# A change to a kernel

A Trainium2 kernel in Tile for eight cores. Each change is traced through the code before it is run; then its result is given, and at the end why.

## The inputs

From the reference program:

~~~python
kernel_name = 'mk_xattn_seq_d1_seqx_r2_b31990'
~~~

The reference program's inputs, by name, type and shape, before any split over the cores:

~~~text
x: bfloat16 [4, 2048, 512]
ctx_768: bfloat16 [4, 77, 384]
L0_xattn_W_text: bfloat16 [512, 512]
L0_xattn_b_text: bfloat16 [512]
L0_xattn_W_audio: bfloat16 [384, 512]
L0_xattn_b_audio: bfloat16 [512]
L0_xattn_W_out: bfloat16 [512, 512]
L0_xattn_b_out: bfloat16 [512]
L0_xattn_g1: bfloat16 [512]
L0_xattn_beta1: bfloat16 [512]
L0_xattn_g2: bfloat16 [512]
L0_xattn_beta2: bfloat16 [512]
L0_xattn_g_out: bfloat16 [512]
L0_xattn_beta_out: bfloat16 [512]
~~~

## The kernel

This version passes the check below.

~~~python
import numpy as np
from concourse import mybir
from concourse.libnrt import get_dma_mask_from_physical, PhysicalAddress
from concourse.replica_groups import logical_to_physical_core_id
ET = mybir.EngineType
ALU = mybir.AluOpType
ACTF = mybir.ActivationFunctionType
AX = mybir.AxisListType
BF = mybir.dt.bfloat16
F32 = mybir.dt.float32
XP = [(0, 1), (1, 1), (2, 2), (4, 2), (6, 2)]
NT = 8
HALVES = range(2)
S = 77
EPS = 1e-5
SCALE = float(1.0 / np.sqrt(np.float32(512)))
GROUPS = [[(1, 2, 3), (4, 5, 6, 7)]] * 4 + [[(1, 2, 3, 4, 5, 6, 7)]] * 4
ORDER = """
warm_mm_512:P warm_mm_512:P warm_mm_256:P warm_mm_256:P ctxT_mm:P warm_mm_512:P ctxT_ev:A xT_mm_0:P vba_mm:P aT_0:P
vba_ev:A aT_1:P xT_ev_0:A aT_2:P warm_mm_256:P warm_mm_256:P vvT:D vr_mm:P mu:P t_mm01_0:P vr_ev:D d:D gg:G
t_mm23_0:P dsq:A m0:G xT_mm_1:P tT_ev_0:D b2:P q:P xT_ev_1:A var:P rk1:A sq_0:D t_mm01_1:P rk2:A b3:D mc:D b4:G
sa_0:P vs_mm:P vw_mm_0:P va_0:D vs_ev:A t_mm23_1:P r1a_0:A gbb:D m:D sc_0:P r1b_0:A c:P tT_ev_1:A vw_mm_1:P u_0:D
cr:D xT_mm_2:P sq_1:A s2_0:D vw_mm_2:P mx_0:D b5:P xT_ev_2:D ex_0:A vw_mm_3:P b6:D xT_mm_3:P b7:D vw_ev:D dg_0:A
eq_0:G eT_mm_0:P sc_1:P eT_ev_0:A res_0:P xT_ev_3:A va_1:D h_mm_0:P r1a_1:A t_mm01_2:P bn_0:D r1b_1:A t_mm23_2:P
ag_0:D s2_1:D t_mm01_3:P r2a_0:G tT_ev_2:A mx_1:D r2b_0:G y1h0_0:D xT_mm_4:P ex_1:A t_mm23_3:P sq_2:D yah0_0:A
dg_1:D eT_mm_1:P y1h1_0:D sc_2:P y2h0_0:G eT_ev_1:A res_1:P eq_1:A xT_ev_4:D tT_ev_3:A h_mm_1:P va_2:D xT_mm_5:P
yah1_0:D r1a_2:A bn_1:D t_mm01_4:P y2h1_0:G r1b_2:A sq_3:A s2_2:D t_mm23_4:P ag_1:D mx_2:D r2a_1:A y1_1:D sc_3:P
ex_2:A r2b_1:A dg_2:A eT_mm_2:P va_3:D xT_mm_6:P ya_1:D tT_ev_4:A res_2:P eT_ev_2:D y2_1:D r1a_3:A h_mm_2:P sq_4:A
xT_ev_5:D bn_2:D eq_2:A r1b_3:A sc_4:P xT_ev_6:A s2_3:D t_mm01_5:P ag_2:D mx_3:D r2a_2:A va_4:D ex_3:A t_mm23_5:P
y1_2:D r1a_4:A r2b_2:A eT_mm_3:P xT_mm_7:P eq_3:A dg_3:D r1b_4:A eT_ev_3:A ya_2:D tT_ev_5:A res_3:P s2_4:D h_mm_3:P
y2_2:D t_mm01_6:P sq_5:A mx_4:D bn_3:D ex_4:A sc_5:P ag_3:D dg_4:A eT_mm_4:P t_mm23_6:P y1_3:D r2a_3:A eT_ev_4:A
r2b_3:A res_4:P xT_ev_7:A va_5:D h_mm_4:P ya_3:D eq_4:A r1a_5:A y2_3:D t_mm01_7:P tT_ev_6:A bn_4:D t_mm23_7:P
r1b_5:A sq_6:A s2_5:D ag_4:D mx_5:D r2a_4:A y1_4:D sc_6:P ex_5:A r2b_4:A dg_5:A eT_mm_5:P va_6:D ya_4:D eq_5:A
r1a_6:A res_5:P eT_ev_5:D y2_4:D r1b_6:A h_mm_5:P tT_ev_7:A s2_6:D bn_5:D sq_7:A ag_5:D mx_6:D sc_7:P r2a_5:A y1_5:D
ex_6:A r2b_5:A dg_6:A va_7:D eT_mm_6:P ya_5:D r1a_7:A eT_ev_6:D res_6:P eq_6:A y2_5:D r1b_7:A h_mm_6:P s2_7:D bn_6:D
ag_6:D mx_7:D r2a_6:A y1_6:D ex_7:A r2b_6:A dg_7:A eT_mm_7:P ya_6:D eT_ev_7:A res_7:P y2_6:D h_mm_7:P eq_7:D bn_7:D
ag_7:D y1_7:D r2a_7:A r2b_7:A ya_7:D y2_7:D
""".split()
def input_shard_spec():
    return {
        "x": (("core_a", "core_b"), "hbm", None),
        "ctx_768": (("core_a", "core_b"), None, None),
    }
def kernel(tc, ins, outs):
    nc = tc.nc
    out = outs[0]
    xv = ins["x"][:, :, :].rearrange("a (p j) d -> p (a j) d", p=128)
    ov = out[:, :, :].rearrange("b (h p j) d -> p (b h) j d", h=2, p=128)
    def vec(name):
        return ins["L0_xattn_" + name]
    with (
        tc.sbuf_pool(name="const", bufs=1) as cp,
        tc.sbuf_pool(name="work", bufs=NT) as wp,
        tc.psum_pool(name="ps_x", bufs=2) as ps_x,
        tc.psum_pool(name="ps_t", bufs=2) as ps_t,
        tc.psum_pool(name="ps_s", bufs=2) as ps_s,
        tc.psum_pool(name="ps_h", bufs=2) as ps_h,
        tc.manual_schedule(engines={ET.PE, ET.Activation, ET.DVE, ET.Pool, ET.SP}),
    ):
        ident = cp.tile([128, 128], BF, name="ident")
        nc.vector.memset(ident[:], 1.0)
        nc.gpsimd.affine_select(ident[:], ident[:], pattern=[[-1, 128]], base=0, channel_multiplier=1, compare_op=ALU.is_equal, fill=0.0)
        warm = cp.tile([128, 512], BF, name="warm")
        nc.vector.memset(warm[:], 0.0)
        inv = cp.tile([128, 128], BF, name="inv")
        nc.vector.memset(inv[:], 1.0 / 512)
        ones = cp.tile([128, 128], BF, name="ones")
        nc.vector.memset(ones[:], 1.0)
        epst = cp.tile([128, 1], F32, name="epst")
        nc.vector.memset(epst[:], EPS)
        mhalf = cp.tile([128, 1], F32, name="mhalf")
        nc.vector.memset(mhalf[:], -0.5)
        m = cp.tile([128, 4, 80], BF, name="m")
        nc.vector.memset(m[:, :, 77:78], 1.0 / 512)
        nc.vector.memset(m[:, :, 78:79], -1.0 / 512)
        bmx = cp.tile([128, S], BF, name="bmx")
        ctx = cp.tile([S, 384], BF, name="ctx")
        wa = [cp.tile([128, 512], BF, name=f"wa{c}") for c in range(3)]
        wt = [cp.tile([128, 2, 512], BF, name=f"wt{c}") for c in range(2)]
        wo = cp.tile([128, 4, 512], BF, name="wo")
        vba = cp.tile([4, 128], BF, name="vba")
        vr = cp.tile([12, 128], BF, name="vr")
        vs = cp.tile([4, 128], BF, name="vs")
        bo = cp.tile([S, 512], BF, name="bo")
        gob = cp.tile([128, 2, 512], BF, name="gob")
        xp = [cp.tile([128, n, 512], BF, name=f"x{i}") for i, (_, n) in enumerate(XP)]
        def load_x(i):
            j, n = XP[i]
            nc.sync.dma_start(out=xp[i][:], in_=xv[:, j : j + n, :])
        def rows(name):
            return vec(name)[:].rearrange("(c p) -> c p", c=4)
        nc.sync.dma_start(out=ctx[:], in_=ins["ctx_768"][0, :, :])
        load_x(0)
        for c in range(3):
            nc.sync.dma_start(out=wa[c][:], in_=vec("W_audio")[c * 128 : (c + 1) * 128, :])
        for c in range(2):
            nc.sync.dma_start(out=wt[c][:], in_=vec("W_text")[c * 256 : (c + 1) * 256, :].rearrange("(c p) h -> p c h", p=128))
        load_x(1)
        nc.sync.dma_start(out=wo[:], in_=vec("W_out")[:, :].rearrange("(c p) h -> p c h", p=128))
        load_x(2)
        nc.sync.dma_start(out=bo[:], in_=vec("b_out")[None, :].broadcast_to([S, 512]))
        for i, n in enumerate(("g_out", "beta_out")):
            nc.sync.dma_start(out=gob[:, i, :], in_=vec(n)[None, :].broadcast_to([128, 512]))
        for i in range(3, len(XP)):
            load_x(i)
        nc.gpsimd.dma_start(out=vba[:], in_=rows("b_audio"))
        for t, i, n in ((vr, 0, "g1"), (vr, 1, "g2"), (vr, 2, "b_text"), (vs, 0, "beta1")):
            nc.gpsimd.dma_start(out=t[4 * i : 4 * i + 4, :], in_=rows(n))
        nc.scalar.preload_act_table_set("natural_log_exp_and_others")
        def W(c, lo=0, hi=512):
            return wt[c // 2][:, c % 2, lo:hi]
        x_of = {j + q: xp[i][:, q, :] for i, (j, n) in enumerate(XP) for q in range(n)}
        mine = [[cp.tile([128, 256], BF, name=f"mine{j}{h}") for h in HALVES] if j == 0 else cp.tile([128, 512], BF, name=f"mine{j}") for j in range(NT)]
        recv = [[cp.tile([128, 7, 256], BF, name=f"recv{j}{h}") for h in HALVES] for j in range(NT)]
        T = [dict() for _ in range(NT)]
        def work(j, name, shape, dt):
            T[j][name] = wp.tile(shape, dt, name=name)
            return T[j][name][:]
        def ps(pool, name, dt=F32):
            return pool.tile([128, 512 if dt == F32 else 1024], dt, name=name)
        def eng(e):
            return {"D": nc.vector, "G": nc.gpsimd}[e]
        def copy(e, dst, src):
            (nc.scalar.copy if e == "A" else nc.vector.tensor_copy)(dst, src)
        def mm(dst, lhsT, rhs, first=False, last=False):
            nc.tensor.matmul(dst, lhsT, rhs, start=first, stop=last, skip_group_check=True)
        def ln(dst, var, bias):
            nc.scalar.activation(dst, var, ACTF.Ln, bias=bias)
        def exph(dst, src):
            nc.scalar.activation(dst, src, ACTF.Exp, scale=-0.5)
        def blk(t, n=128):
            return t[:].rearrange("p (k s) -> p k s", k=4)[:, :, :n]
        ctxT = cp.tile([128, 3, S], BF, name="ctxT")
        baT = cp.tile([128, 4], BF, name="baT")
        vvT = cp.tile([128, 4, S], BF, name="vvT")
        d = cp.tile([128, 4, S], BF, name="d")
        dsq = cp.tile([128, 4, S], BF, name="dsq")
        m0 = cp.tile([128, 4, S], BF, name="m0")
        mc = cp.tile([128, 4, S], BF, name="mc")
        vT = cp.tile([128, 4, 4], BF, name="vT")
        gg = cp.tile([128, 4], F32, name="gg")
        ggm = cp.tile([128, 4], BF, name="ggm")
        bg = cp.tile([128, 4], BF, name="bg")
        bgf = cp.tile([128, 4], F32, name="bgf")
        rk = cp.tile([128, S], F32, name="rk")
        cr = cp.tile([128, S], F32, name="cr")
        vw = cp.tile([S, 512], BF, name="vw")
        bm = cp.tile([128, 1], F32, name="bm")
        bc = cp.tile([128, 4], F32, name="bc")
        bsq = cp.tile([128, 4], BF, name="bsq")
        bcn = cp.tile([128, 4], BF, name="bcn")
        epsb = cp.tile([128, 1], F32, name="epsb")
        P = {}
        def col(v, k):
            return v[:, k : k + 1].broadcast_to([128, 128])
        def wide(v, n=S):
            return v.unsqueeze(2).broadcast_to([128, 4, n])
        def rep(v):
            return v.unsqueeze(1).broadcast_to([128, 4, S])
        def ctxT_mm(e):
            P["ctx"] = ps(ps_x, "xT_ps", BF)
            for c in range(3):
                nc.tensor.transpose(P["ctx"][:, c * 128 : c * 128 + S], ctx[:, c * 128 : (c + 1) * 128], ident[:S, :S])
        def ctxT_ev(e):
            copy(e, ctxT[:], P["ctx"][:, :384].rearrange("p (c s) -> p c s", c=3)[:, :, :S])
        def aT(c, e):
            if c == 0:
                P["a"] = ps(ps_t, "t_ps")
            for k in range(4):
                mm(P["a"][:, k * 128 : k * 128 + S], wa[c][:, k * 128 : (k + 1) * 128], ctxT[:, c, :], c == 0 and k == 0, c == 2 and k == 3)
        def vba_mm(e):
            P["ba"] = ps(ps_x, "xT_ps", BF)
            nc.tensor.transpose(P["ba"][:, :4], vba[:], ident[:4, :4])
        def vba_ev(e):
            copy(e, baT[:], P["ba"][:, :4])
        def vvT_(e):
            nc.vector.tensor_tensor(vvT[:], blk(P["a"], S), wide(baT[:]), ALU.add)
        def mu(e):
            P["mq"] = ps(ps_s, "small")
            for k in range(4):
                mm(P["mq"][:, :S], inv[:], vvT[:, k, :], k == 0, k == 3)
        def d_(e):
            nc.vector.tensor_tensor(d[:], vvT[:], rep(P["mq"][:, :S]), ALU.subtract)
        def cols(name, src, k, n):
            def mm_(e):
                P[name] = ps(ps_x, "xT_ps", BF)
                nc.tensor.transpose(P[name][:, : 4 * n], src[:], ident[: 4 * n, : 4 * n])
            def ev_(e):
                copy(e, vT[:, k : k + n].rearrange("p a b -> p (a b)"), P[name][:, : 4 * n])
            return mm_, ev_
        vr_mm, vr_ev = cols("vr", vr, 0, 3)
        vs_mm, vs_ev = cols("vs", vs, 3, 1)
        def gg_(e):
            if e == "G":
                nc.gpsimd.tensor_tensor(gg[:], vT[:, 0], vT[:, 1], ALU.mult)
                nc.gpsimd.tensor_scalar(gg[:], gg[:], SCALE, None, ALU.mult)
                nc.gpsimd.tensor_scalar(ggm[:], gg[:], 1.0 / 512, None, ALU.mult)
            else:
                nc.vector.scalar_tensor_tensor(gg[:], vT[:, 0], SCALE, vT[:, 1], ALU.mult, ALU.mult)
                nc.vector.tensor_scalar(ggm[:], gg[:], 1.0 / 512, None, ALU.mult)
        def gbb(e):
            if e == "G":
                nc.gpsimd.tensor_tensor(bgf[:], vT[:, 3], vT[:, 1], ALU.mult)
                nc.gpsimd.tensor_scalar(bg[:], bgf[:], SCALE, None, ALU.mult)
            else:
                nc.vector.scalar_tensor_tensor(bg[:], vT[:, 3], SCALE, vT[:, 1], ALU.mult, ALU.mult)
        def dsq_(e):
            nc.scalar.activation(dsq[:], d[:], ACTF.Square)
        def q(e):
            for k in range(4):
                mm(P["mq"][:, 128 : 128 + S], col(ggm, k), d[:, k, :], False, k == 3)
        def m0_(e):
            eng(e).tensor_tensor(m0[:], d[:], wide(gg[:]), ALU.mult)
        def var(e):
            P["kv"] = ps(ps_h, "h_ps")
            for k in range(4):
                mm(P["kv"][:, :S], inv[:], dsq[:, k, :], k == 0, k == 3)
        def rk1(e):
            ln(rk[:], P["kv"][:, :S], epst[:])
        def rk2(e):
            exph(rk[:], rk[:])
        def mc_(e):
            nc.vector.tensor_tensor(mc[:], m0[:], rep(P["mq"][:, 128 : 128 + S]), ALU.subtract)
        def c(e):
            for k in range(4):
                mm(P["kv"][:, 128 : 128 + S], col(bg, k), d[:, k, :], False, k == 3)
        def cr_(e):
            nc.vector.tensor_tensor(cr[:], P["kv"][:, 128 : 128 + S], rk[:], ALU.mult)
        def m_(e):
            eng(e).tensor_tensor(m[:, :, :S], mc[:], rep(rk[:]), ALU.mult)
        def vw_mm(k, e):
            if k == 0:
                P["vw"] = ps(ps_h, "h_ps")
            mm(P["vw"][:S], vvT[:, k, :], wo[:, k, :], k == 0, k == 3)
        def vw_ev(e):
            nc.vector.tensor_tensor(vw[:], P["vw"][:S], bo[:], ALU.add)
        def b2(e):
            P["b"] = ps(ps_t, "t_ps")
            for k in range(4):
                mm(P["b"][:, :1], inv[:], vT[:, 2, k : k + 1], k == 0)
        def b3(e):
            nc.vector.tensor_copy(bm[:], P["b"][:, :1])
        def b4(e):
            nc.gpsimd.tensor_scalar(bc[:], vT[:, 2], bm[:], None, ALU.subtract)
            nc.gpsimd.tensor_scalar(m[:, :, 79], bc[:], 2.0 / 512, None, ALU.mult)
            nc.gpsimd.tensor_tensor(bsq[:], bc[:], bc[:], ALU.mult)
            nc.gpsimd.tensor_scalar(bcn[:], bc[:], 1.0 / 128, None, ALU.mult)
        def b5(e):
            for k in range(4):
                mm(P["b"][:, 4:5], inv[:], bsq[:, k : k + 1])
            for k in range(4):
                mm(P["b"][:, 128 : 128 + S], col(bcn, k), m[:, k, :S], False, k == 3)
        def b6(e):
            copy(e, bmx[:], P["b"][:, 128 : 128 + S])
        def b7(e):
            if e == "A":
                nc.scalar.activation(epsb[:], P["b"][:, 4:5], ACTF.Identity, bias=epst[:])
            else:
                nc.vector.tensor_scalar(epsb[:], P["b"][:, 4:5], EPS, None, ALU.add)
        def xT_mm(j, e):
            T[j]["xT_ps"] = ps(ps_x, "xT_ps", BF)
            for c in range(4):
                nc.tensor.transpose(T[j]["xT_ps"][:, c * 128 : (c + 1) * 128], x_of[j][:, c * 128 : (c + 1) * 128], ident[:])
        def xT_ev(j, e):
            copy(e, work(j, "xT", [128, 512], BF), T[j]["xT_ps"][:, :512])
        def t_mm(j, c):
            for k in range(4):
                mm(blk(T[j]["t"])[:, k], W(c, k * 128, (k + 1) * 128), blk(T[j]["xT"])[:, c], c == 0 and k == 0, c == 3 and k == 3)
        def t_mm01(j, e):
            T[j]["t"] = ps(ps_t, "t_ps")
            t_mm(j, 0)
            t_mm(j, 1)
        def t_mm23(j, e):
            t_mm(j, 2)
            t_mm(j, 3)
        def tT_ev(j, e):
            t = work(j, "tT", [128, 512], BF)
            if j == 0:
                nc.vector.tensor_tensor(t.rearrange("p (k s) -> p k s", k=4), blk(T[j]["t"]), wide(vT[:, 2], 128), ALU.add)
            else:
                copy(e, t, T[j]["t"][:])
        def sq(j, e):
            t = work(j, "sq", [128, 512], BF)
            if e == "A":
                nc.scalar.activation(t, T[j]["tT"][:], ACTF.Square)
            else:
                eng(e).tensor_tensor(t, T[j]["tT"][:], T[j]["tT"][:], ALU.mult)
        def sq_sum(j, last):
            for k in range(4):
                mm(T[j]["sm"][:, 79:80], blk(T[j]["sq"])[:, k], inv[:, :1], False, last and k == 3)
        def sa(j, e):
            T[j]["sm"] = ps(ps_s, "small")
            for k in range(4):
                mm(T[j]["sm"][:, 77:79], blk(T[j]["tT"])[:, k], m[:, k, 77:79], k == 0)
            sq_sum(j, False)
        def sc(j, e):
            if j == 0:
                for k in range(4):
                    mm(T[j]["sm"][:, :S], blk(T[j]["tT"])[:, k], mc[:, k, :S], False, k == 3)
            else:
                T[j]["sm"] = ps(ps_s, "small")
                mm(T[j]["sm"][:, :S], ones[:], bmx[:], True)
                for k in range(4):
                    mm(T[j]["sm"][:, :80], blk(T[j]["tT"])[:, k], m[:, k, :])
                sq_sum(j, True)
        def va(j, e):
            sm = T[j]["sm"]
            nc.vector.tensor_scalar(work(j, "r", [128, 1], F32), sm[:, 77:78], sm[:, 78:79], sm[:, 79:80], ALU.mult, ALU.add)
        def add(dst, x, y):
            (nc.gpsimd.tensor_scalar(dst, x, y, None, ALU.add) if isinstance(y, float) else nc.gpsimd.tensor_tensor(dst, x, y, ALU.add))
        def rs_a(e, dst, var, eps):
            if e == "A":
                ln(dst, var, epst[:] if isinstance(eps, float) else eps)
            else:
                add(dst, var, eps)
        def rs_b(e, dst):
            if e == "A":
                exph(dst, dst)
            else:
                nc.gpsimd.tensor_tensor(dst, dst, mhalf[:], ALU.pow)
        def r1a(j, e):
            rs_a(e, T[j]["r"][:], T[j]["r"][:], epsb[:] if j else EPS)
        def r1b(j, e):
            rs_b(e, T[j]["r"][:])
        def u(j, e):
            nc.vector.tensor_tensor(work(j, "u", [128, S], F32), T[j]["sm"][:, :S], rk[:], ALU.mult)
        def s2(j, e):
            src = T[j]["sm"][:, :S] if j else T[j]["u"][:]
            nc.vector.scalar_tensor_tensor(work(j, "s2", [128, S], F32), src, T[j]["r"][:], cr[:], ALU.mult, ALU.add)
        def mx(j, e):
            nc.vector.tensor_reduce(work(j, "nmax", [128, 1], F32), T[j]["s2"][:], AX.X, ALU.max, negate=True)
        def ex(j, e):
            nc.scalar.activation(work(j, "e", [128, S], BF), T[j]["s2"][:], ACTF.Exp, bias=T[j]["nmax"][:], accum_out=work(j, "esum", [128, 1], F32))
        def eT_mm(j, e):
            T[j]["eT_ps"] = T[j]["sm"][:S, 256:320].bitcast(BF)
            nc.tensor.transpose(T[j]["eT_ps"], T[j]["e"][:], ident[:])
        def eT_ev(j, e):
            copy(e, work(j, "eT", [S, 128], BF), T[j]["eT_ps"])
        def dg(j, e):
            t = work(j, "dg", [128, 128], BF)
            if e == "A":
                nc.scalar.activation(t, ident[:], ACTF.Copy, scale=T[j]["esum"][:])
            else:
                eng(e).tensor_scalar(t, ident[:], T[j]["esum"][:], None, ALU.mult)
        def eq(j, e):
            t = work(j, "eq", [128, 1], F32)
            if e == "A":
                nc.scalar.activation(t, T[j]["esum"][:], ACTF.Square, scale=float(EPS**0.5))
            else:
                eng(e).tensor_scalar(t, T[j]["esum"][:], T[j]["esum"][:], EPS, ALU.mult, ALU.mult)
        def res(j, e):
            T[j]["h"] = ps(ps_h, "h_ps")
            mm(T[j]["h"][:], T[j]["dg"][:], x_of[j], True)
        def h_mm(j, e):
            mm(T[j]["h"][:], T[j]["eT"][:], vw[:], False, True)
        def bn(j, e):
            nc.vector.bn_stats(work(j, "bst", [128, 6], F32), T[j]["h"][:])
        def ag(j, e):
            nc.vector.bn_aggr(work(j, "bmv", [128, 2], F32), T[j]["bst"][:])
        def r2a(j, e):
            rs_a(e, work(j, "ro", [128, 1], F32), T[j]["bmv"][:, 1:2], T[j]["eq"][:])
        def r2b(j, e):
            rs_b(e, T[j]["ro"][:])
        def nm(j, e):
            nc.vector.scalar_tensor_tensor(work(j, "nm", [128, 1], F32), T[j]["bmv"][:, 0:1], -1.0, T[j]["ro"][:], ALU.mult, ALU.mult)
        def z(j, e):
            nc.scalar.activation(work(j, "z", [128, 512], BF), T[j]["h"][:], ACTF.Identity, bias=T[j]["nm"][:], scale=T[j]["ro"][:])
        def zg(j, e):
            eng(e).tensor_tensor(work(j, "ya", [128, 512], BF), T[j]["z"][:], gob[:, 0, :], ALU.mult)
        def cols_of(t, h):
            return t[:] if h is None else t[:, 256 * h : 256 * h + 256]
        def y1(j, e, h=None):
            if "z" not in T[j]:
                work(j, "z", [128, 512], BF)
            nc.vector.scalar_tensor_tensor(cols_of(T[j]["z"], h), cols_of(T[j]["h"], h), T[j]["bmv"][:, 0:1], cols_of(gob[:, 0], h), ALU.subtract, ALU.mult)
        def ya(j, e, h=None):
            if "ya" not in T[j]:
                work(j, "ya", [128, 512], BF)
            dst, src = cols_of(T[j]["ya"], h), cols_of(T[j]["z"], h)
            if e == "A":
                nc.scalar.activation(dst, src, ACTF.Copy, scale=T[j]["ro"][:])
            else:
                nc.vector.tensor_scalar(dst, src, T[j]["ro"][:], None, ALU.mult)
        def y2(j, e, h=None):
            eng(e).tensor_tensor((mine[j] if h is None else mine[j][h])[:], cols_of(T[j]["ya"], h), cols_of(gob[:, 1], h), ALU.add)
        o = y2
        def half(f, h):
            return lambda j, e: f(j, e, h)
        y1h0, y1h1, yah0, yah1, y2h0, y2h1 = (half(f, h) for f in (y1, ya, y2) for h in range(2))
        def half_of(j, h):
            return mine[j][h][:] if j == 0 else mine[j][:, 256 * h : 256 * h + 256]
        def sem(j, h, k):
            return cc.sems[2 * sum(map(len, GROUPS[:j])) + h * len(GROUPS[j]) + k]
        def send_all():
            for arm in tc.SwitchCoreId([ET.Pool, ET.SP], n=256):
                me = arm.logical % 8
                mask = {}
                for r in range(1, 8):
                    src = PhysicalAddress.from_phys(logical_to_physical_core_id(arm.logical - me + r, arm.node_id_4))
                    dst = PhysicalAddress.from_phys(logical_to_physical_core_id(arm.logical - me, arm.node_id_4))
                    mask[r] = get_dma_mask_from_physical(src.phys, dst.phys)
                if me == 0:
                    cc.wait_entry_barrier(synchronizes=[])
                    for j in range(NT):
                        for h in HALVES:
                            for k, g in enumerate(GROUPS[j]):
                                cc.wait_inc(sem(j, h, k), sum(mask[r].bit_count() for r in g), acquire=[recv[j][h][:, g[0] - 1 : g[-1], :]])
                for j in range(NT):
                    for f, jj, e in late:
                        if jj == j:
                            f(j, e)
                    for h in HALVES:
                        if me:
                            k = [me in g for g in GROUPS[j]].index(True)
                            cc.remote_dma(
                                recv[j][h][:, me - 1, :], half_of(j, h), remote_sem=sem(j, h, k),
                                pid=dst.pnc, routing_id=dst.rid, dma_engine_mask=mask[me],
                            )
                            continue
                        for k, g in enumerate(GROUPS[j]):
                            if j == 0 and h == 0:
                                nc.sync.dma_start(out=ov[:, 0, j, 256 * k : 256 * k + 256], in_=mine[j][k][:])
                            elif h == k == 0:
                                nc.sync.dma_start(out=ov[:, 0, j, :], in_=mine[j][:])
                            nc.sync.dma_start(out=ov[:, g[0] : g[-1] + 1, j, 256 * h : 256 * h + 256], in_=recv[j][h][:, g[0] - 1 : g[-1], :])
        P["warm"] = ps(ps_h, "h_ps")
        def warm_mm(n, e):
            mm(P["warm"][:, :n], warm[:, :128], warm[:, :n], True, True)
        with tc.collective(
            replica_groups=[list(range(8))], shared_outs=[t[:] for l in recv for t in l], sems=2 * sum(map(len, GROUPS))
        ) as cc:
            late = []
            steps = dict(locals())
            for s in ORDER:
                name, e = s.split(":")
                name, _, j = name.rpartition("_") if name.rpartition("_")[2].isdigit() else (name, "", "")
                f = steps[name + "_"] if name + "_" in steps else steps[name]
                if e == "G" and name == "y2":
                    late.append((f, int(j), e))
                elif j:
                    f(int(j), e)
                else:
                    f(e)
            send_all()
~~~

## The check

Each version is built for the chip and then run in the instruction-level simulator with its race detector on. The run must end, and the outputs must be finite and agree with the reference within bounds. A version can fail by a data race, a semaphore race, a deadlock, NaN or inf, wrong values, a read of memory that it has not written, or a refusal by the build. The simulator fills memory that was never written with NaN and refuses most reads of bytes that still belong to an earlier tile. Tile gives a tile its slot at its first write; tiles of one tag take their slots in the order in which the code first writes them, while other ready work may be reordered; a deadlock over slots is found when the kernel is built. The race detector takes semaphore waits and drains, with what follows from them, as order. Queue order serves between TensorE's matmuls and transposes, except in the row-tile case below; on another engine it does not order a compute instruction's write after an earlier compute instruction's read, whatever the distance. It also counts as data races, when nothing orders them, two engines on one PSUM bank and 32-partition quadrant, reads included; two matmuls from different row tiles of one tiling mode into one bank and quadrant; and two Pool instructions in which different Q7 cores both read or both write the same 16 partitions, the cores being counted from each operand's start partition. A wait on an engine's compute instruction covers its earlier compute instructions. Most reads of SBUF or PSUM bytes last written under another tensor's name are refused, padding included.

## Change 1, to the kernel above

~~~diff
--- before.py
+++ after.py
@@ -406,10 +406,10 @@
                             for k, g in enumerate(GROUPS[j]):
                                 cc.wait_inc(sem(j, h, k), sum(mask[r].bit_count() for r in g), acquire=[recv[j][h][:, g[0] - 1 : g[-1], :]])
                 for j in range(NT):
-                    for f, jj, e in late:
-                        if jj == j:
-                            f(j, e)
                     for h in HALVES:
+                        for name, f, jj, e in late:
+                            if jj == j and (h == (name == "y2h1") if me else h == 0):
+                                f(j, e)
                         if me:
                             k = [me in g for g in GROUPS[j]].index(True)
                             cc.remote_dma(
@@ -435,8 +435,8 @@
                 name, e = s.split(":")
                 name, _, j = name.rpartition("_") if name.rpartition("_")[2].isdigit() else (name, "", "")
                 f = steps[name + "_"] if name + "_" in steps else steps[name]
-                if e == "G" and name == "y2":
-                    late.append((f, int(j), e))
+                if e == "G" and name in ("y2", "y2h0", "y2h1"):
+                    late.append((name, f, int(j), e))
                 elif j:
                     f(int(j), e)
                 else:
~~~

### Trace

1. Hunk one moves the `late` loop from once per `j` to inside `for h in HALVES`, with a filter on `name`, `me` and `h`. Hunk two widens the test from `y2` to `("y2", "y2h0", "y2h1")` and stores a four-tuple. Touched: `late`, the Pool adds that write `mine[0][0]` and `mine[0][1]`, and their place relative to the remote DMAs and `ov` stores. No shape, tag, PSUM bank or semaphore index changes.

2. Which entries reach `late`? The ORDER tokens `y2_1` to `y2_7` all carry `:D`, so they still run in the loop. `y2h0_0:G` and `y2h1_0:G` split with `rpartition("_")` into `y2h0`, `0` and `y2h1`, `0`. Previously `late` was empty; now it holds exactly two entries, both `j` 0, engine G. Lookup: `y2h0_` is not in `steps`, so `steps["y2h0"]` is the half lambda. The tuple has four fields and the loop unpacks four.

3. Does the filter run each half exactly once, before its use? It parses as `(h == (name == "y2h1")) if me else (h == 0)`.
 - `me`=3, `j`=0, `h`=0: `0 == False` is true for y2h0; `0 == True` is false for y2h1. One add writes `mine[0][0]`, then `remote_dma` reads `half_of(0, 0)`, the same tile.
 - `h`=1: y2h1 only, then `half_of(0, 1)`.
 - `me`=0, `h`=0: both adds. The stores for `k`=0 and `k`=1 then read `mine[j][0]` and `mine[j][1]`; `GROUPS[0]` has two groups, so both are stored. `h`=1 runs neither.
 - `j`=4 and `j`=7: `jj == j` fails, and `mine[j]` was written on DVE before `send_all()`.
 Every read follows its writer in the code, under the same name.

4. Are the add's inputs alive that late? `ya` comes from `wp` with `bufs=NT`, eight slots for eight tiles, so ya_7 does not take ya_0's slot. `gob` is a constant tile. `yah0_0:A` writes columns 0 to 255 and `yah1_0:D` columns 256 to 511, both earlier in ORDER. `y2` calls no `work`, so a repeated call per arm makes no new tile. The operands are SBUF bf16, [128, 256]; Pool may read and write these. The arm list names `ET.Pool`, so the engine is permitted there.

5. Does moving the two adds alter Pool's order against its other work? Pool's ORDER entries are gg, m0, b4, eq_0, r2a_0, r2b_0, y2h0_0, y2h1_0. The two were already last there, so no other of these ORDER entries jumps over them. The two adds write different tiles and read the same input partitions from the same cores, each core its own 16; no different-core overlap arises.

6. Could a DMA read `mine[0][0]` before Pool finishes? The Trainium skill's GPSIMD page says completion gates what waits on the instruction's semaphore, so queue order alone would not do. The add and the DMA access one tile, and Tile generates the semaphore from that RAW dependence; the add's wait on ACT or DVE comes the same way from `ya`. At `h`=1, y2h1 writes another tile than the one the first remote DMA is reading, so no WAR exists.

7. Can the first write to `mine[0][h]` within alternative arms confuse allocation or waits? The tiles sit in `cp`, `bufs=1`, each under its own name, so nobody else competes for the slot. Arms 0, 8 and 16 already acquire `recv` and then read it by DMA, so dependencies between tracked accesses in exclusive arms already occur. How the builder resets its clock per arm is not printed; nothing printed shows it losing the `ya` wait.

8. Deadlock on core 0? Its adds now come after `cc.wait_entry_barrier` and all the `wait_inc` calls. Those wait for arrivals from cores 1 to 7. A sender's path is ya, y2h0, `remote_dma`, none of which reads core 0's `mine`. Core 0's adds feed only its own stores. No cycle forms even if Pool blocks on every wait.

9. Semaphore counts: each `sem(j, h, k)` still receives one DMA per peer in its group, and the wait still sums the masks' bits over the group. For `j`=0 the groups have 3 and 4 peers, one send per half each. Unchanged.

10. Weighing: the arithmetic is identical and only placement moves. The riskiest new access is the arm's Pool write to `mine[0][h]` followed at once by `remote_dma`; the shared tile in `half_of(j, h)` closes it through Tile's dependency. The residual risk is the builder's unseen treatment of compute instructions inside arms. The forecast is a pass.

Verdict before the run: it passes the check (chance of passing: 83 in 100).

### Result

The version passed the check.

## Why change 1 passed

A near version read memory that it had not written, or went out of bounds:

~~~text
concourse.bass_interp.WorkerFailure: Worker process crashed during simulation: 1 (exit code 1)
Worker 1 raised RuntimeError: Attempt to read data for sbuf tensor mine01_170 (id: 32) accessed memory that's uninitialized
~~~

From that version to this one:

~~~diff
--- before.py
+++ after.py
@@ -409,5 +409,5 @@
                     for h in HALVES:
                         for name, f, jj, e in late:
-                            if jj == j and h == (name == "y2h1"):
+                            if jj == j and (h == (name == "y2h1") if me else h == 0):
                                 f(j, e)
                         if me:
~~~

The weak spot is core 0. Its `h` = 0 pass stores both halves of `mine[0]`, because `for k, g in enumerate(GROUPS[j])` meets `if j == 0 and h == 0:` for `k` = 0 and 1, with `in_=mine[j][k][:]`. `GROUPS[0]` has two groups, so `mine01` is read before the `h` = 1 pass begins. The other cores send one half per pass through `half_of(j, h)`.

The filter `(h == (name == "y2h1") if me else h == 0)` matches both uses: a sender adds half `h` just before sending it, and core 0 runs both adds at `h` = 0.

The near version had only `h == (name == "y2h1")`. On core 0 that runs only `y2h0` at `h` = 0, then stores `mine[0][1]`, whose add comes one pass later. Its message names `mine01_170` as uninitialized. The message names worker 1, not an arm; but the two filters differ only for `me` = 0, so the read is core 0's store, the only printed read of `mine01` ahead of its add.

The deciding rule comes from the code and the message: each read must follow its writer in traced order. Tile makes semaphores for accesses it has seen, so a writer traced after its reader cannot feed it.

The trace in hindsight. The forecast was right. Step 3 decided it: it ran `me`=3 and `me`=0 by hand and found both adds ahead of core 0's two stores. Step 8 is false where it says of the `wait_inc` calls "Those wait for arrivals from cores 1 to 7": by default `cc.wait_inc` executes nothing and holds no engine; core 0's later accesses to the `recv` buffers in `acquire=` wait. Its finding of no cycle stands. The counts in steps 2, 5 and 9 recount correctly: two `late` entries, eight Pool entries in ORDER, groups of 3 and 4. Step 7 rested on builder behaviour in arms that is not printed; the pass settles that doubt for the build and the simulator, not for the chip.

To carry over. When writes move into a loop that differs per core, list for each kind of core which pieces each trip reads, and check that every piece's write is traced before that trip's read; here core 0 reads both halves in its first trip while senders read one.
